# A change to a kernel

A Trainium2 kernel in raw Bass. Each change is traced through the code before it is run; then its result is given, and at the end why.

## The inputs

From the reference program:

~~~python
kernel_name = 'mk_decoder_preln_d1_seqx_r8_6ef2df'
~~~

The reference program's inputs, by name, type and shape:

~~~text
x: float32 [8, 256, 128]
ctx_1024: float32 [8, 1601, 128]
mask_Bx1x1xS2_ff0: float32 [8, 1, 1, 1601]
L0_attn_Wq: float32 [128, 128]
L0_attn_Wk: float32 [128, 128]
L0_attn_Wv: float32 [128, 128]
L0_attn_Wo: float32 [128, 128]
L0_attn_rel_emb: float32 [32, 16]
L0_xattn_cq_w: float32 [128, 128]
L0_xattn_cq_b: float32 [128]
L0_xattn_ck_w: float32 [128, 128]
L0_xattn_ck_b: float32 [128]
L0_xattn_cv_w: float32 [128, 128]
L0_xattn_cv_b: float32 [128]
L0_xattn_co_w: float32 [128, 128]
L0_xattn_co_b: float32 [128]
L0_xattn_co_g: float32 [128]
L0_xattn_co_be: float32 [128]
L0_xattn_sq_w: float32 [128, 128]
L0_xattn_sq_b: float32 [128]
L0_xattn_sk_w: float32 [128, 128]
L0_xattn_sk_b: float32 [128]
L0_xattn_sv_w: float32 [128, 128]
L0_xattn_sv_b: float32 [128]
L0_xattn_so_w: float32 [128, 128]
L0_xattn_so_b: float32 [128]
L0_xattn_so_g: float32 [128]
L0_xattn_so_be: float32 [128]
L0_xattn_fi_w: float32 [128, 512]
L0_xattn_fi_b: float32 [512]
L0_xattn_fo_w: float32 [512, 128]
L0_xattn_fo_b: float32 [128]
L0_xattn_fo_g: float32 [128]
L0_xattn_fo_be: float32 [128]
L0_ffn_w_gate: float32 [128, 8]
L0_ffn_w_gate_up: float32 [8, 128, 1024]
L0_ffn_w_down: float32 [8, 512, 128]
~~~

## The kernel

This version passes the check below. Parts that the changes do not touch are left out, as marked.

~~~python
import numpy as np
import concourse.bass as bass
from concourse import mybir
from contextlib import ExitStack
F32 = mybir.dt.float32
BF16 = mybir.dt.bfloat16
U32 = mybir.dt.uint32
ALU = mybir.AluOpType
ACT = mybir.ActivationFunctionType
AX = mybir.AxisListType
B, S, D = 8, 256, 128
H, HD = 16, 8
NCTX = 1601
TOK = B * S
NT = TOK // 128
QT = S // 128
PAIRS = H // 2
# ... lines 18 to 21 left out
SCALE = float(HD) ** -0.5
FF = 512
FT = FF // 128
E = 8
EPS = 1e-5
NBUCKET = 32
# ... lines 28 to 34 stand in the diff
    rel = np.arange(NREL) - (S - 1)
    bucket = (np.abs(rel)[:, None] >= starts[None, :]).sum(1) + np.where(rel > 0, NBUCKET // 2, 0)
    return (np.arange(NBUCKET)[:, None] == bucket[None, :]).astype(np.float32)
def head_selector():
    sel = np.zeros((128, 2 * (HD + 1)), np.float32)
    for c in range(4):
        for r in range(HD + 1):
            sel[32 * c + r, (HD + 1) * (c % 2) + r] = 1.0
    return sel
class Build:
    def __init__(self, nc, ins, out):
        self.nc, self.ins, self.out = nc, ins, out
        self.stack = ExitStack()
        self.names = 0
        self.sems = []
    def sb(self, name, shape, dt=F32, stack=None):
        self.names += 1
        return (stack or self.stack).enter_context(self.nc.sbuf_tensor(f"{name}_{self.names}", shape, dt))
    def sem(self, name, stack):
# ... lines 54 to 56 left out
        self.sems.append(self.nc.alloc_semaphore(f"{name}_{self.names}"))
# ... lines 58 to 62 left out
def allocate(k):
    nc = k.nc
    k.X = k.sb("X", [128, NT, D])
    k.Y = k.sb("Y", [128, NT, D])
    k.CA = k.sb("CA", [128, NT, D])
    k.XT = k.sb("XT", [128, TOK])
    k.WQK = k.sb("WQK", [128, 6, D])
# ... lines 70 to 73 left out
    k.COLS = k.sb("COLS", [128, 12])
    k.ID = k.sb("ID", [128, 128])
    k.IDB = k.sb("IDB", [128, 128], BF16)
    k.FLIP = k.sb("FLIP", [128, 128], BF16)
    k.SEL = k.sb("SEL", [128, 2 * (HD + 1)])
    k.STAT = k.sb("STAT", [128, NT, 6])
# ... lines 80 to 91 stand in the diff
    k.dV = dram("bias_queries", [H, NREL], BF16)
    k.dQ = [dram(f"q_parts{i}", [3, 2, HD, PAIRS, TOK], BF16) for i in range(3)]
    k.dK = [dram(f"k_parts{i}", [3, 2, HD, PAIRS, TOK], BF16) for i in range(3)]
    k.dC = dram("ctx_k_parts", [B, 2, 3, HD, PAIRS, NCTX], BF16)
    k.dMask = dram("mask_parts", [B, 3, NCTX], BF16)
ROW = {n: i for i, n in enumerate(["cv_b", "co_b", "co_g", "co_be", "sv_b", "so_b", "so_g", "so_be",
                                   "fo_b", "fo_g", "fo_be"])}
COL = {"cq": 0, "ck": 1, "sq": 2, "sk": 3, "fi": 4}
WQ = {"A": 0, "C": 2, "S": 4}
def permuted(ap):
    return ap.rearrange("a (p s d) -> a s d p", p=PAIRS, s=2)
def phase_setup(k):
    nc, I = k.nc, k.ins
    with ExitStack() as st:
# ... lines 106 to 115 left out
        mask = k.sb("mask", [B, NCTX], stack=st)
        mparts = k.sb("mparts", [B, 3, NCTX], BF16, stack=st)
# ... lines 118 to 153 left out
        def _(pl):
            pl.wait_ge(loaded, n_loads)
            nc.gpsimd.tensor_copy(mparts[:, 0, :], mask[:, :]).then_inc(pool, 1)
            pl.wait_ge(pool, 1)
            nc.gpsimd.tensor_tensor(mask[:, :], mask[:, :], mparts[:, 0, :], ALU.subtract).then_inc(pool, 1)
            pl.wait_ge(pool, 2)
            nc.gpsimd.tensor_copy(mparts[:, 1, :], mask[:, :]).then_inc(pool, 1)
            pl.wait_ge(pool, 3)
            nc.gpsimd.tensor_tensor(mparts[:, 2, :], mask[:, :], mparts[:, 1, :], ALU.subtract).then_inc(pool, 1)
        @block.vector
        def _(v):
# ... lines 165 to 170 left out
            nc.vector.tensor_copy(k.IDB[:, :], k.ID[:, :]).then_inc(dve, 1)
# ... lines 172 to 176 left out
            nc.vector.tensor_copy(f[:, :], k.RING[0][0:H, 0:NREL]).then_inc(dve, 1)
# ... lines 178 to 186 left out
            nc.vector.tensor_copy(fv[:, :], k.RING[1][0:H, 0:NREL]).then_inc(dve, 1)
# ... lines 188 to 212 left out
def phase_norm(k, src, dst, then_transpose=True):
    nc = k.nc
    with ExitStack() as st:
# ... lines 216 to 224 left out
        def _(v):
# ... lines 226 to 231 left out
            nc.vector.tensor_scalar(k.RSTD[:, :], k.MV[:, :, 1], EPS, None, ALU.add).then_inc(eps_added, 1)
# ... lines 233 to 237 left out
        def _(pl):
            pl.wait_ge(eps_added, 1)
# ... lines 240 to 248 left out
        def _(act):
            for g in range(NT // 4):
                act.wait_ge(turned, g + 1)
                nc.scalar.activation(k.XT[:, 512 * g:512 * (g + 1)], k.RING[g], ACT.Copy)
def split_parts(eng, ns, sem, base, parts, x):
    ns.tensor_copy(parts[0], x).then_inc(sem, 1)
    eng.wait_ge(sem, base + 1)
    ns.tensor_tensor(x, x, parts[0], ALU.subtract).then_inc(sem, 1)
    eng.wait_ge(sem, base + 2)
    ns.tensor_copy(parts[1], x).then_inc(sem, 1)
    eng.wait_ge(sem, base + 3)
    ns.tensor_tensor(parts[2], x, parts[1], ALU.subtract).then_inc(sem, 1)
def phase_projections(k, name, bq, bk, bv, keys):
    nc = k.nc
    wq, n = WQ[name], {"A": 0, "C": 1, "S": 2}[name]
    items = [("q", c) for c in range(4)] + ([("k", c) for c in range(4)] if keys else [])
    with ExitStack() as st:
        xf = k.sb("xf", [128, 2, 512], stack=st)
        parts = k.sb("parts", [128, 2, 3, TOK], BF16, stack=st)
# ... lines 268 to 272 left out
        stored = k.sem("stored", st)
        loaded = k.sem("loaded", st)
        v_taken = k.sem("v_taken", st)
        block = st.enter_context(nc.Block())
        @block.tensor
        def _(pe):
# ... lines 279 to 285 stand in the diff
                    t = 4 * g + j
                    last = nc.tensor.matmul(k.RING[g][:, 128 * j:128 * (j + 1)], k.XT[:, 128 * t:128 * (t + 1)],
                                            k.WVO[:, wq, :], start=True, stop=True)
                last.then_inc(v_ready, 1)
        @block.scalar
        def _(act):
            for i, (what, c) in enumerate(items):
                act.wait_ge(projected, i + 1)
# ... lines 294 to 300 stand in the diff
        def _(v):
            for i, (what, c) in enumerate(items):
                v.wait_ge(copied, i + 1)
                split_parts(v, nc.vector, split, 4 * i,
                            [parts[:, int(what == "k"), a, 512 * c:512 * (c + 1)] for a in range(3)], xf[:, i % 2, :])
            for g in range(NT // 4 if keys else 0):
                v.wait_ge(v_ready, g + 1)
                src = k.RING[g].rearrange("p (t d) -> p t d", t=4)
                if bv is None:
                    nc.vector.tensor_copy(k.VN[:, 4 * g:4 * g + 4, :], src)
                else:
                    nc.vector.tensor_tensor(k.VN[:, 4 * g:4 * g + 4, :], src,
                                            k.ROWS[:, bv:bv + 1, :].broadcast_to([128, 4, D]), ALU.add)
        @block.gpsimd
        def _(pl):
            if name == "A":
                nc.gpsimd.memset(k.QP[0:96, :, :, :], 0.0).then_inc(cleared, 1)
                nc.gpsimd.memset(k.QP[96:128, :, :, :], 1.0).then_inc(cleared, 1)
            if name == "C":
                nc.gpsimd.memset(k.QP[96:99, :, :, :], 0.0).then_inc(cleared, 1)
            if name != "C":
                nc.gpsimd.memset(k.KP[96:128, :, :], 0.0).then_inc(cleared, 1)
                pl.wait_ge(cleared, 3 if name == "A" else 1)
                nc.gpsimd.memset(k.KP[96:99, :, :], 1.0)
        @block.sync
        def _(sp):
            made = 0
            sides = [("q", k.dQ[n], k.QP)] + ([("k", k.dK[n], k.KP)] if keys else [])
            for j, (what, dram, _) in enumerate(sides):
                sp.wait_ge(split, 16 * (j + 1))
                for a in range(3):
                    sp.dma_start(dram.ap()[a].rearrange("s d p n -> (s d p) n"), parts[:, j, a, :]).then_inc(stored, 16)
# ... lines 333 to 345 left out
def phase_load_bias(k):
    nc = k.nc
    with ExitStack() as st:
# ... lines 349 to 352 left out
        block = st.enter_context(nc.Block())
        @block.sync
        def _(sp):
            for half in range(2):
                src = bass.AP(tensor=k.dV.ap().tensor, offset=half * H // 2 * NREL,
                              ap=[[1, 128], [NREL, H // 2], [1, BW]])
                sp.dma_start(flipped[half].rearrange("p (h c) -> p h c", h=H // 2), src).then_inc(loaded, 16)
            for a in range(3):
                src = bass.AP(tensor=k.dU.ap().tensor, offset=a * H * NREL, ap=[[1, 128], [NREL, H], [1, BW]])
# ... lines 362 to 364 left out
        def _(pe):
            pe.wait_ge(loaded, 80)
            for i, (half, a) in enumerate(pieces):
                if i >= 2:
                    pe.wait_ge(taken, i - 1)
                nc.tensor.matmul(k.RING[i % 2], k.FLIP[:, :], flipped[half][:, a:a + 512], start=True, stop=True).then_inc(turned, 1)
        @block.scalar
        def _(act):
            for i, (half, a) in enumerate(pieces):
# ... lines 374 to 425 stand in the diff
        JUNK = k.sb("JUNK", [128, 4, S], BF16, stack=st) if bias else None
        if cross:
            CN = k.sb("CN", [128, T, D], stack=st)
            CT = k.sb("CT", [128, T * 128], stack=st)
            KF = k.sb("KF", [128, 2, CW], stack=st)
            KPARTS = k.sb("KPARTS", [128, 3, N], BF16, stack=st)
        def sem(n):
            return k.sem(n, st)
        m_ready, m_read = sem("m_ready"), sem("m_read")
        neg_ready, max_split, m_turned, m_rows = sem("neg_ready"), sem("max_split"), sem("m_turned"), sem("m_rows")
        s_ready, exp_done, pv_done = sem("s_ready"), sem("exp_done"), sem("pv_done")
        o_read, sums_turned, rec_done, sums_done = sem("o_read"), sem("sums_turned"), sem("rec_done"), sem("sums_done")
        vp_ready, psum_cleared, vp_cleared = sem("vp_ready"), sem("psum_cleared"), sem("vp_cleared")
        vn_cleared = sem("vn_cleared")
        if cross:
            ctx_in, ctx_turned, ctx_t_taken = sem("ctx_in"), sem("ctx_turned"), sem("ctx_t_taken")
            k_made, k_taken, k_split, k_stored = sem("k_made"), sem("k_taken"), sem("k_split"), sem("k_stored")
            v_made, v_taken = sem("v_made"), sem("v_taken")
            kp_in = [sem(f"kp_in{p}") for p in range(PAIRS)]
        block = st.enter_context(nc.Block())
        def units(b, p, per, extra=0):
# ... lines 447 to 454 stand in the diff
        @block.tensor
        def _(pe):
            pe.sem_inc(pv_done, PV0)
            pe.sem_inc(m_turned, MT0)
            px_user = [None]
            def px_round(user):
                if px_user[0] is not None:
                    pe.wait_ge(*px_user[0])
                px_user[0] = user
            def keys(p, b, a, n, height=128):
                if cross:
# ... lines 466 to 492 stand in the diff
                if bias:
                    for a in range(3):
                        last = nc.tensor.matmul(bank[:, :], k.FLIP[:, :],
# ... lines 496 to 519 stand in the diff
                px_round((sums_done, units(b, p, 1, 1 + ONE)))
                for qt in range(QT):
                    last = nc.tensor.matmul(k.PX[:, 32 * qt:32 * qt + 2 * (HD + 1)],
                                            OT[:, p % 2, 128 * qt:128 * (qt + 1)], k.SEL[:, :], start=True, stop=True)
                last.then_inc(sums_turned, 1)
            def prepare(b, what, i):
                done = b * 4 + (i + 1)
                if what == "T":
                    if i == 0:
                        pe.wait_ge(ctx_in, b * 32 + 32)
                    px_round((ctx_t_taken, done))
                    for j, t in enumerate(fours[i]):
                        m = rows[t]
                        last = nc.tensor.transpose(k.PX[:, 128 * j:128 * j + m], CN[0:m, t, :], k.ID[0:m, 0:m])
                    last.then_inc(ctx_turned, 1)
                elif what == "K":
                    if i == 0:
                        pe.wait_ge(ctx_t_taken, b * 4 + 4)
                    px_round((k_taken, done))
                    a, w = chunks[i]
                    nc.tensor.matmul(k.PX[:, 0:w], k.WQK[:, WQ["C"] + 1, :], CT[:, a:a + w],
                                     start=True, stop=True).then_inc(k_made, 1)
                else:
                    px_round((v_taken, done))
                    for j, t in enumerate(fours[i]):
                        m = rows[t]
# ... lines 546 to 589 stand in the diff
                nc.scalar.copy(k.QP[ROW_M:ROW_M + 3, p, :, bass.ds(b * S, S)],
# ... lines 591 to 597 stand in the diff
                if what == "T":
                    act.wait_ge(ctx_turned, b * 4 + (i + 1))
                    w = min(512, N - 512 * i)
                    nc.scalar.copy(CT[:, 512 * i:512 * i + w], k.PX[:, 0:w]).then_inc(ctx_t_taken, 1)
                else:
                    act.wait_ge(k_made, b * 4 + (i + 1))
                    act.wait_ge(k_split, b * 16 + (4 * (i - 1) + SPLIT0))
# ... lines 605 to 629 stand in the diff
            v.sem_inc(sums_done, ONE)
            v.sem_inc(sums_turned, 1)
# ... lines 632 to 664 stand in the diff
                sums = k.PX[:, 0:32 * QT].rearrange("p (q c) -> p q c", q=QT)[:, :, 0:2 * (HD + 1)]
                sums = sums.rearrange("p q (s c) -> p q s c", s=2)
                nc.vector.reciprocal(REC[:, :, :], sums[:, :, :, HD]).then_inc(rec_done, 1)
                v.wait_ge(rec_done, units(b, p, 1, 1))
                out = k.CA[:, bass.ds(b * QT, QT), 16 * p:16 * (p + 1)].rearrange("p q (s c) -> p q s c", s=2)
                nc.vector.tensor_tensor(out, sums[:, :, :, 0:HD],
                                        REC[:, :, :].unsqueeze(3).broadcast_to([128, QT, 2, HD]),
                                        ALU.mult).then_inc(sums_done, 1)
            def take_values(b, i, first=False):
                v.wait_ge(v_made, b * 4 + (i + 1))
                if not first:
                    v.wait_ge(vp_ready, b * PAIRS)
                for j, t in enumerate(fours[i]):
                    m = rows[t]
# ... lines 679 to 709 stand in the diff
            if cross:
                pl.sem_inc(k_split, SPLIT0 - 4)
            nc.gpsimd.memset(VP[:, :, :, :, :], 1.0).then_inc(vp_cleared, 1)
            nc.gpsimd.memset(ZERO[:, :], 0.0).then_inc(vp_cleared, 1)
            def copy(out, x):
                zero = ZERO[:, :]
                while len(zero.shape) < len(x.shape):
                    zero = zero.unsqueeze(1)
# ... lines 718 to 725 stand in the diff
                pl.wait_ge(max_split, units(b, p, 4, 2 + SPLIT0))
                copy(parts[1], x).then_inc(max_split, 1)
                pl.wait_ge(max_split, units(b, p, 4, 3 + SPLIT0))
                nc.gpsimd.tensor_tensor(parts[2], x, parts[1], ALU.subtract).then_inc(max_split, 1)
            def split_keys(b, i):
                pl.wait_ge(k_taken, b * 4 + (i + 1))
                a, w = chunks[i]
                x, parts, done = KF[:, i % 2, 0:w], [KPARTS[:, j, a:a + w] for j in range(3)], SPLIT0 - 4 + 4 * i
                copy(parts[0], x).then_inc(k_split, 1)
                pl.wait_ge(k_split, b * 16 + (done + 1))
                nc.gpsimd.tensor_tensor(x, x, parts[0], ALU.subtract).then_inc(k_split, 1)
                pl.wait_ge(k_split, b * 16 + (done + 2))
                copy(parts[1], x).then_inc(k_split, 1)
                pl.wait_ge(k_split, b * 16 + (done + 3))
                nc.gpsimd.tensor_tensor(parts[2], x, parts[1], ALU.subtract).then_inc(k_split, 1)
            def place_values(b, p):
                if cross:
                    copy(VP[:, p, :, :, 0:HD], k.VN[:, 0:T, 16 * p:16 * (p + 1)].rearrange("p t (s c) -> p t s c", s=2)
                         ).then_inc(vp_ready, 1)
                else:
# ... lines 746 to 785 stand in the diff
                ctx = k.ins["ctx_1024"].rearrange("b n d -> (b n) d")
                dC = k.dC.ap().rearrange("b s a d p n -> (b s a d) p n")
                dM = k.dMask.ap().rearrange("b a n -> (b a) n")
                full = NCTX // 128
                def load_context(b):
                    sp.dma_start(CN[:, 0:full, :], ctx[bass.ds(b * NCTX, full * 128), :]
                                 .rearrange("(t p) d -> p t d", p=128)).then_inc(ctx_in, 16)
                    sp.dma_start(CN[0:rows[full], full, :],
                                 ctx[bass.ds(b * NCTX + full * 128, rows[full]), :]).then_inc(ctx_in, 16)
                def store_parts(b):
                    sp.wait_ge(k_split, b * 16 + (16 + SPLIT0 - 4))
                    for s in range(2):
                        for a in range(3):
                            r = (s * 3 + a) * HD
                            sp.dma_start(dC[bass.ds(b * 48 + r, HD), :, :].rearrange("d p n -> (d p) n"),
                                         KPARTS[64 * s:64 * (s + 1), a, :]).then_inc(k_stored, 16)
                    sp.wait_ge(k_stored, b * 96 + 96)
                def load_keys(b, p):
                    for s in range(2):
                        for t, parts in ((0, 3), (3, 2), (5, 1)):
                            r = HROWS * s + HD * t
                            sp.dma_start(k.KP[r:r + HD * parts, p, 0:N],
                                         dC[bass.ds(b * 48 + 24 * s, HD * parts), p, :]).then_inc(kp_in[p], 16)
                    sp.dma_start(k.KP[ROW_MASK:ROW_MASK + 3, p, 0:N], dM[bass.ds(b * 3, 3), :]).then_inc(kp_in[p], 16)
                load_context(0)
                store_parts(0)
                for p in range(PAIRS):
                    load_keys(0, p)
                with sp.Fori(0, LAST_BATCH) as b:
# ... lines 815 to 817 left out
                    for p in range(PAIRS):
                        sp.wait_ge(s_ready, units(b, p, T, T))
                        load_keys(b + 1, p)
def phase_output(k, o_weight, o_bias, residual, gain, beta, ffn=False):
    nc = k.nc
    with ExitStack() as st:
# ... lines 824 to 834 left out
        def _(pe):
            def front(g):
# ... lines 837 to 876 left out
        def _(act):
            for g in range(NG):
# ... lines 879 to 886 left out
                else:
# ... lines 888 to 890 left out
                    nc.scalar.copy(CT[:, g % 2, :], k.RING[g % 2]).then_inc(ca_taken, 1)
# ... lines 892 to 896 left out
        def _(v):
            for g in range(NG):
# ... lines 899 to 901 left out
                if gain is None:
                    nc.vector.tensor_tensor(k.X[:, four, :], ps, residual[:, four, :], ALU.add).then_inc(added, 1)
                    continue
                nc.vector.tensor_tensor(HS[:, four, :], ps, k.ROWS[:, o_bias:o_bias + 1, :].broadcast_to([128, 4, D]),
                                        ALU.add).then_inc(added, 1)
                v.wait_ge(added, g + 1)
                nc.vector.tensor_tensor(HS[:, four, :], HS[:, four, :], residual[:, four, :], ALU.add).then_inc(biased, 1)
# ... lines 909 to 911 left out
            if gain is not None:
# ... lines 913 to 916 left out
                nc.vector.tensor_scalar(k.RSTD[:, :], k.MV[:, :, 1], EPS, None, ALU.add).then_inc(eps_added, 1)
                v.wait_ge(rstd, 1)
                for g in range(NG):
# ... lines 920 to 928 left out
                    nc.vector.tensor_tensor(k.Y[:, four, :], HS[:, four, :],
                                            k.ROWS[:, beta:beta + 1, :].broadcast_to([128, 4, D]),
                                            ALU.add).then_inc(done, 1)
# ... lines 932 to 935 left out
        def _(pl):
            if gain is not None:
                pl.wait_ge(eps_added, 1)
                nc.gpsimd.tensor_tensor(k.RSTD[:, :], k.RSTD[:, :], k.HALF[:, :], ALU.pow).then_inc(rstd, 1)
def phase_experts(k):
    nc = k.nc
    CH = 4
    with ExitStack() as st:
# ... lines 944 to 958 left out
        logits, step, exp_done = k.sem("logits", st), k.sem("gate_step", st), k.sem("exp_done", st)
# ... lines 960 to 967 left out
        def _(sp):
            sp.dma_start(WG[:, :], k.ins["L0_ffn_w_gate"]).then_inc(small_in, 16)
            sp.dma_start(IOTA[:, :], k.ins["iota"]).then_inc(small_in, 16)
            def load(e, slot):
                sp.dma_start(WU[:, slot, :], gu[bass.ds(e * D, D), :]).then_inc(w_in[slot], 16)
                sp.dma_start(WD[:, slot, :, :],
                             dn[bass.ds(e * FF, FF), :].rearrange("(f p) n -> p f n", p=128)).then_inc(w_in[slot], 16)
            load(0, 0)
            load(1, 1)
            with sp.Fori(0, E // 2 - 1) as i:
                for slot in range(2):
                    sp.wait_ge(down, i * (2 * CH) + CH * (slot + 1))
                    load(i * 2 + (slot + 2), slot)
            sp.wait_ge(added, E * CH + Z)
            sp.dma_start(k.out.rearrange("b (q p) d -> p (b q) d", p=128), k.X[:, :, :]).then_inc(out_done, 16)
            sp.wait_ge(out_done, 16)
        @block.tensor
        def _(pe):
# ... lines 986 to 990 left out
            def up(e, slot, c):
                for f in range(FT):
# ... lines 993 to 997 left out
                    nc.tensor.matmul(k.RING[2 + f % 2], WU[:, slot, FF + 128 * f:FF + 128 * (f + 1)],
                                     k.XT[:, 512 * c:512 * (c + 1)], start=True, stop=True).then_inc(u_made, 1)
# ... lines 1000 to 1009 left out
            with pe.Fori(0, E // 2) as i:
                for slot in range(2):
                    e = i * 2 + slot
                    pe.wait_ge(w_in[slot], i * 32 + 32)
# ... lines 1014 to 1019 left out
        def _(act):
            act.sem_inc(silu_done, Z)
            act.wait_ge(step, 2)
            nc.scalar.activation(LG[:, :, :], LG[:, :, :], ACT.Exp).then_inc(exp_done, 1)
            with act.Fori(0, E) as e:
                for c in range(CH):
                    for f in range(FT):
# ... lines 1027 to 1029 left out
                        nc.scalar.activation(SI[:, f, :], k.RING[f % 2], ACT.Silu).then_inc(silu_done, 1)
        @block.vector
        def _(v):
# ... lines 1033 to 1035 left out
            def then(ins):
                n[0] += 1
                ins.then_inc(step, 1)
                v.wait_ge(step, n[0])
# ... lines 1040 to 1044 left out
            v.wait_ge(exp_done, 1)
# ... lines 1046 to 1094 left out
            k.QP = k.sb("QP", [128, PAIRS, 2, TOK], BF16, stack=st)
# ... lines 1096 to 1139 left out
~~~

## The check

Each version is built for the chip and then run in the instruction-level simulator with its race detector on. The run must end, and the outputs must be finite and agree with the reference within bounds. A version can fail by a data race, a semaphore race, a deadlock, NaN or inf, wrong values, a read of memory that it has not written, or a refusal by the build. The simulator fills memory that was never written with NaN and refuses most reads of bytes that still belong to an earlier tile.

## Change 1, to the kernel above

~~~diff
--- before.py
+++ after.py
@@ -28,7 +28,6 @@
 NREL = 2 * S - 1
 BW = S + 128
 CTX_TILES = (NCTX + 127) // 128
-CTX_SPLIT = (NCTX + 1) // 2
 LAST_BATCH = B - 1
 def one_hot_positions():
     starts = np.array([1, 2, 3, 4, 5, 6, 7, 8, 12, 16, 23, 32, 46, 64, 91])
@@ -80,12 +79,9 @@
     k.MV = k.sb("MV", [128, NT, 2])
     k.RSTD = k.sb("RSTD", [128, NT])
     k.HALF = k.sb("HALF", [128, NT])
-    k.PM = [k.stack.enter_context(nc.psum_tensor(f"PM{i}", [128, 1024], F32)) for i in range(2)]
-    k.PS = [k.stack.enter_context(nc.psum_tensor(f"PS{i}", [128, 512], F32)) for i in range(2)]
-    k.PO = k.stack.enter_context(nc.psum_tensor("PO", [128, 512], F32))
-    k.PX = k.stack.enter_context(nc.psum_tensor("PX", [128, 512], F32))
-    k.RING = [k.PM[0][:, 0:512], k.PM[0][:, 512:1024], k.PM[1][:, 0:512], k.PM[1][:, 512:1024],
-              k.PS[0][:, :], k.PS[1][:, :], k.PO[:, :], k.PX[:, :]]
+    k.BANK = [k.stack.enter_context(nc.psum_tensor(f"bank{i}", [128, 512], F32)) for i in range(8)]
+    k.RING = [bank[:, :] for bank in k.BANK]
+    k.PO, k.PX = k.BANK[6], k.BANK[7]
     def dram(name, shape, dt):
         return nc.dram_tensor(name, shape, dt, kind="Internal")
     k.dU = dram("bias_keys", [3, H, NREL], BF16)
@@ -279,7 +275,7 @@
             for i, (what, c) in enumerate(items):
                 if i >= 2:
                     pe.wait_ge(copied, i - 1)
-                nc.tensor.matmul(k.PS[i % 2][:, :], k.WQK[:, wq + (what == "k"), :], k.XT[:, 512 * c:512 * (c + 1)],
+                nc.tensor.matmul(k.RING[i % 2], k.WQK[:, wq + (what == "k"), :], k.XT[:, 512 * c:512 * (c + 1)],
                                  start=True, stop=True).then_inc(projected, 1)
             for g in range(NT // 4 if keys else 0):
                 for j in range(4):
@@ -294,7 +290,7 @@
                 if i >= 2:
                     act.wait_ge(split, 4 * (i - 1))
                 bias = (bq if what == "q" else bk)
-                nc.scalar.activation(xf[:, i % 2, :], k.PS[i % 2][:, :], ACT.Identity,
+                nc.scalar.activation(xf[:, i % 2, :], k.RING[i % 2], ACT.Identity,
                                      bias=k.COLS[:, bias:bias + 1] if bias is not None else 0.0,
                                      scale=SCALE if what == "q" else 1.0).then_inc(copied, 1)
         @block.vector
@@ -374,52 +370,57 @@
                 act.wait_ge(turned, i + 1)
                 o = half * (H // 2 * BW) + a
                 nc.scalar.copy(out[:, o:o + 512], k.RING[i % 2]).then_inc(taken, 1)
-def step_plan(p, last, T, G, cross, ahead):
-    grains = [] if last and p + ahead >= PAIRS else [("g", j) for j in range(G)]
-    rounds = [] if last and p == PAIRS - 1 else [("m", 0)]
-    if cross and not last and p in (1, 2, 3, 4, 5, 6):
-        i = (p - 1) // 2
-        rounds += [("TKV"[i], 2 * ((p - 1) % 2) + j) for j in range(2)]
-    plan, slots = [], T + 1
-    held = 1 if G < 4 else 2
-    front, back = grains[:len(grains) - held], grains[len(grains) - held:]
-    for i in range(slots):
-        if i < T:
-            plan.append(("s", i))
-        plan += rounds[len(rounds) * i // slots:len(rounds) * (i + 1) // slots] if T > 2 else []
-        if i >= 1:
-            plan.append(("v", i - 1))
-        plan += front[len(front) * i // slots:len(front) * (i + 1) // slots]
-    plan.append(("o", 0))
-    if T <= 2:
-        plan += rounds
-    plan += back
-    if grains:
-        plan.append(("neg", 0))
-    plan.append(("norm", 0))
-    return plan
+def ring_slot(i, size, period):
+    if i >= size:
+        return i % size, size
+    return i, i + period - max(n for n in range(period) if n % size == i)
+def cross_plan(p):
+    T, G, LEAD, HELD = CTX_TILES, 4 * QT * 2, 3, 3
+    rounds = {1: [("T", i, 0) for i in range(4)], 2: [("K", 0, 0), ("K", 1, 0)], 3: [("K", 2, 0), ("K", 3, 0)],
+              4: [("V", 0, 0), ("V", 1, 0)], 5: [("V", 2, 0), ("V", 3, 0)]}.get(p, [])
+    rounds = [("m", 0, 1)] + rounds
+    front = G - HELD
+    plan = []
+    for j in range(T):
+        t = j + LEAD
+        plan.append(("s", t % T, t // T))
+        if 3 <= j < 3 + 2 * len(rounds) and j % 2 == 1:
+            plan.append(rounds[(j - 3) // 2])
+        if j % 2 == 1 or j == T - 1:
+            plan.append(("v", j // 2, 0))
+        plan += [("g", g, 2) for g in range(front * j // T, front * (j + 1) // T)]
+    plan.append(("o", 0, 0))
+    plan += [("g", g, 2) for g in range(front, G)]
+    return plan + [("neg", 0, 2), ("norm", 0, 0)]
+def self_plan(p):
+    return [("norm", 0, 0), ("s", 0, 2), ("s", 1, 2), ("v", 0, 1), ("o", 0, 1), ("g", 0, 5), ("m", 0, 3), ("g", 1, 5),
+            ("neg", 0, 5)]
 def phase_attention(k, name):
     nc = k.nc
     cross, bias = name == "C", name == "A"
     T = CTX_TILES if cross else QT
     N = NCTX if cross else S
     rows = [min(128, N - 128 * t) for t in range(T)]
-    grains = ([(s, qt, a, e) for s in range(2) for qt in range(QT) for a, e in ((0, CTX_SPLIT), (CTX_SPLIT, N))]
+    CW = (NCTX + 3) // 4
+    chunks = [(c * CW, min(CW, N - c * CW)) for c in range(4)]
+    grains = ([(s, qt, a, w) for s in range(2) for qt in range(QT) for a, w in chunks]
               if cross else [(s, None, 0, N) for s in range(2)])
     G = len(grains)
-    AHEAD = 2
-    CW = (NCTX + 3) // 4
-    chunks = [(c * CW, min(CW, N - c * CW)) for c in range(4)]
+    NV = (T + 1) // 2
+    NP = 8 if cross else 4
+    GRAIN_BANKS, SCORE_BANKS = k.BANK[0:3], k.BANK[3:6]
+    VALUES_AHEAD = 0 if cross else 1
+    EARLY = 2 if cross else 5
     fours = [list(range(t, min(t + 4, T))) for t in range(0, T, 4)]
     LOADS = 7
-    EXP0, PV0, READ0, ONE, SPLIT0, MT0 = 2, 4, 2, 1, 8, 2
+    EXP0, PV0, READ0, ONE, SPLIT0, MT0 = 8, 8, 8, 1, 16, 4
     with ExitStack() as st:
         VP = k.sb("VP", [128, PAIRS, T, 2, HD + 1], stack=st)
-        PT = k.XT[:, :].rearrange("p (r n) -> p r n", r=4)
+        PT = k.sb("PT", [128, NP, 2 * S], stack=st) if cross else k.XT[:, :].rearrange("p (r n) -> p r n", r=NP)
         OT = k.sb("OT", [128, 2, S], stack=st)
-        MG = k.sb("MG", [128, 2, 4, 2], stack=st)
-        MN = k.sb("MN", [128, 2, 4], stack=st)
-        MP = k.sb("MP", [128, 2, 4, 3], BF16, stack=st)
+        MG = k.sb("MG", [128, 4, 4, 4], stack=st)
+        MN = k.sb("MN", [128, 4, 4], stack=st)
+        MP = k.sb("MP", [128, 4, 4, 3], BF16, stack=st)
         REC = k.sb("REC", [128, QT, 2], stack=st)
         TOUCH = k.sb("TOUCH", [1, 8], stack=st)
         ZERO = k.sb("ZERO", [128, 1], stack=st)
@@ -447,8 +448,23 @@
             return b * (PAIRS * per) + (p * per + extra)
         def shift(b, p, by):
             return (b, p + by) if p + by < PAIRS else (b + 1, p + by - PAIRS)
-        def plan(p, last):
-            return step_plan(p, last, T, G, cross, AHEAD)
+        def plan(b, p, last):
+            items = []
+            for what, i, ahead in (cross_plan(p) if cross else self_plan(p)):
+                if what in ("T", "K", "V"):
+                    if not last:
+                        items.append((what, i, b + 1, None))
+                elif p + ahead >= 0 and not (last and p + ahead >= PAIRS):
+                    items.append((what, i, *shift(b, p, ahead)))
+            return items
+        def all_steps(eng, step):
+            for p in range(-EARLY, 0):
+                step(0, p, False)
+            with eng.Fori(0, LAST_BATCH) as b:
+                for p in range(PAIRS):
+                    step(b, p, False)
+            for p in range(PAIRS):
+                step(LAST_BATCH, p, True)
         first_rounds = [("T", i) for i in range(4)] + [("K", i) for i in range(4)] + [("V", i) for i in range(4)]
         if not cross:
             first_rounds = []
@@ -466,27 +482,27 @@
                     return k.KP[0:height, p, a:a + n]
                 return k.KP[0:height, p, bass.ds(b * S + a, n)]
             def grain(b, p, g):
-                s, qt, a, e = grains[g]
-                pe.wait_ge(m_read, units(b, p, G, g - 1 + READ0))
+                s, qt, a, w = grains[g]
+                slot, ago = ring_slot(p * G + g, 3, PAIRS * G)
+                bank = GRAIN_BANKS[slot]
+                pe.wait_ge(m_read, units(b, p, G, g - ago + 1 + READ0))
                 if cross:
                     if g == 0:
                         pe.wait_ge(kp_in[p], b * (16 * LOADS) + 16 * LOADS)
-                    for c in range(a, e, 512):
-                        w = min(512, e - c)
-                        last = nc.tensor.matmul(k.PM[g % 2][:, c - a:c - a + w],
-                                                k.QP[:, p, s, bass.ds(b * S + 128 * qt, 128)],
-                                                keys(p, b, c, w), start=True, stop=True)
+                    last = nc.tensor.matmul(bank[:, 0:w], k.QP[:, p, s, bass.ds(b * S + 128 * qt, 128)],
+                                            keys(p, b, a, w), start=True, stop=True)
                 else:
                     for qt in range(QT):
-                        last = nc.tensor.matmul(k.PM[g % 2][:, S * qt:S * (qt + 1)],
+                        last = nc.tensor.matmul(bank[:, S * qt:S * (qt + 1)],
                                                 k.QP[0:ROW_M, p, s, bass.ds(b * S + 128 * qt, 128)],
                                                 keys(p, b, 0, S, ROW_M), start=True, stop=True)
                 last.then_inc(m_ready, 1)
             def score_tile(b, p, t):
                 if t == 0:
                     pe.wait_ge(m_rows, units(b, p, 1, 1))
-                pe.wait_ge(exp_done, units(b, p, T, t - 1 + EXP0))
-                bank = k.PS[(p * T + t) % 2]
+                slot, ago = ring_slot(p * T + t, 3, PAIRS * T)
+                bank = SCORE_BANKS[slot]
+                pe.wait_ge(exp_done, units(b, p, T, t - ago + 1 + EXP0))
                 n = rows[t]
                 last = nc.tensor.matmul(bank[0:n, :], keys(p, b, 128 * t, n),
                                         k.QP[:, p, :, bass.ds(b * S, S)], start=True, stop=not bias)
@@ -496,24 +512,25 @@
                                                 k.U[:, a, 2 * p:2 * p + 2, 128 - 128 * t:128 - 128 * t + S],
                                                 start=False, stop=(a == 2))
                 last.then_inc(s_ready, 1)
-            def values(b, p, t):
-                pe.wait_ge(exp_done, units(b, p, T, t + 1 + EXP0))
-                if t == 0:
+            def values(b, p, i):
+                tiles = [t for t in (2 * i, 2 * i + 1) if t < T]
+                pe.wait_ge(exp_done, units(b, p, T, tiles[-1] + 1 + EXP0))
+                if i == 0:
                     pe.wait_ge(o_read, units(b, p, 1, ONE))
                     pe.wait_ge(vp_ready, units(b, p, 1, 1))
-                n = rows[t]
-                for s in range(2):
-                    c = 2 * (t % 2) + s
-                    last = nc.tensor.matmul(k.PO[32 * c:32 * c + HD + 1, 0:S], VP[0:n, p, t, s, :],
-                                            PT[0:n, (p * T + t) % 4, S * s:S * (s + 1)],
-                                            start=(t < 2), stop=(t >= T - 2), skip_group_check=True)
+                for t in tiles:
+                    for s in range(2):
+                        c = 2 * (t % 2) + s
+                        last = nc.tensor.matmul(k.PO[32 * c:32 * c + HD + 1, 0:S], VP[0:rows[t], p, t, s, :],
+                                                PT[0:rows[t], (p * T + t) % NP, S * s:S * (s + 1)],
+                                                start=(t < 2), stop=(t >= T - 2), skip_group_check=True)
                 last.then_inc(pv_done, 1)
             def max_rows(b, p):
                 pe.wait_ge(max_split, units(b, p, 4, 4 + SPLIT0))
                 px_round((m_rows, units(b, p, 1, 1)))
                 out = k.PX[:, :].bitcast(BF16)
                 for j in range(4):
-                    last = nc.tensor.transpose(out[96:99, 128 * j:128 * (j + 1)], MP[:, p % 2, j, :], k.IDB[:, :])
+                    last = nc.tensor.transpose(out[96:99, 128 * j:128 * (j + 1)], MP[:, p % 4, j, :], k.IDB[:, :])
                 last.then_inc(m_turned, 1)
             def head_sums(b, p):
                 pe.wait_ge(o_read, units(b, p, 1, 1 + ONE))
@@ -546,44 +563,31 @@
                         last = nc.tensor.matmul(k.PX[0:m, 128 * j:128 * (j + 1)], CT[:, 128 * t:128 * t + m],
                                                 k.WVO[:, WQ["C"], :], start=True, stop=True)
                     last.then_inc(v_made, 1)
+            run = {"s": score_tile, "v": values, "g": grain, "m": lambda b, p, i: max_rows(b, p),
+                   "norm": lambda b, p, i: head_sums(b, p)}
             def step(b, p, last):
-                for what, i in plan(p, last):
-                    if what == "s":
-                        score_tile(b, p, i)
-                    elif what == "v":
-                        values(b, p, i)
-                    elif what == "g":
-                        grain(*shift(b, p, AHEAD), i)
-                    elif what == "m":
-                        max_rows(*shift(b, p, 1))
-                    elif what == "norm":
-                        head_sums(b, p)
+                if p == 0:
+                    px_user[0] = ((sums_done, units(b, 0, 1, ONE)) if cross else (m_rows, units(b, 2, 1, 1)))
+                for what, i, ub, up in plan(b, p, last):
+                    if what in run:
+                        run[what](ub, up, i)
                     elif what in ("T", "K", "V"):
-                        prepare(b + 1, what, i)
+                        prepare(ub, what, i)
             pe.wait_ge(psum_cleared, 2)
             for what, i in first_rounds:
                 prepare(0, what, i)
-            for u in range(AHEAD):
-                for g in range(G):
-                    grain(0, u, g)
-            max_rows(0, 0)
-            with pe.Fori(0, LAST_BATCH) as b:
-                px_user[0] = (sums_done, units(b, 0, 1, ONE))
-                for p in range(PAIRS):
-                    step(b, p, False)
-            for p in range(PAIRS):
-                if p == 0:
-                    px_user[0] = (sums_done, units(LAST_BATCH, 0, 1, ONE))
-                step(LAST_BATCH, p, True)
+            all_steps(pe, step)
         @block.scalar
         def _(act):
             act.sem_inc(exp_done, EXP0)
             act.sem_inc(o_read, ONE)
             def exponentials(b, p, t):
                 act.wait_ge(s_ready, units(b, p, T, t + 1))
-                act.wait_ge(pv_done, units(b, p, T, t - 3 + PV0))
+                unit, tile = divmod(p * T + t - NP, T)
+                act.wait_ge(pv_done, b * (PAIRS * NV) + (unit * NV + tile // 2 + 1 + PV0))
                 n = rows[t]
-                nc.scalar.activation(PT[0:n, (p * T + t) % 4, :], k.PS[(p * T + t) % 2][0:n, :],
+                nc.scalar.activation(PT[0:n, (p * T + t) % NP, :],
+                                     SCORE_BANKS[ring_slot(p * T + t, 3, PAIRS * T)[0]][0:n, :],
                                      ACT.Exp).then_inc(exp_done, 1)
             def place_maxima(b, p):
                 act.wait_ge(m_turned, units(b, p, 1, 1 + MT0))
@@ -591,7 +595,7 @@
                                k.PX[:, :].bitcast(BF16)[ROW_M:ROW_M + 3, 0:2 * S].rearrange("r (s n) -> r s n", s=2)
                                ).then_inc(m_rows, 1)
             def read_sums(b, p):
-                act.wait_ge(pv_done, units(b, p, T, T + PV0))
+                act.wait_ge(pv_done, units(b, p, NV, NV + PV0))
                 act.wait_ge(sums_turned, units(b, p, 1, 0) + 1)
                 nc.scalar.copy(OT[:, p % 2, :], k.PO[:, 0:S]).then_inc(o_read, 1)
             def take(b, what, i):
@@ -605,25 +609,17 @@
                     a, w = chunks[i]
                     nc.scalar.activation(KF[:, i % 2, 0:w], k.PX[:, 0:w], ACT.Identity,
                                          bias=k.COLS[:, COL["ck"]:COL["ck"] + 1]).then_inc(k_taken, 1)
+            run = {"s": exponentials, "m": lambda b, p, i: place_maxima(b, p), "o": lambda b, p, i: read_sums(b, p)}
             def step(b, p, last):
-                for what, i in plan(p, last):
-                    if what == "s":
-                        exponentials(b, p, i)
-                    elif what == "m":
-                        place_maxima(*shift(b, p, 1))
-                    elif what == "o":
-                        read_sums(b, p)
+                for what, i, ub, up in plan(b, p, last):
+                    if what in run:
+                        run[what](ub, up, i)
                     elif what in ("T", "K"):
-                        take(b + 1, what, i)
+                        take(ub, what, i)
             for what, i in first_rounds:
                 if what != "V":
                     take(0, what, i)
-            place_maxima(0, 0)
-            with act.Fori(0, LAST_BATCH) as b:
-                for p in range(PAIRS):
-                    step(b, p, False)
-            for p in range(PAIRS):
-                step(LAST_BATCH, p, True)
+            all_steps(act, step)
         @block.vector
         def _(v):
             v.sem_inc(m_read, READ0)
@@ -632,33 +628,33 @@
             nc.vector.memset(k.PO[:, :], 0.0).then_inc(psum_cleared, 1)
             nc.vector.memset(k.PX[:, :], 0.0).then_inc(psum_cleared, 1)
             def maxima(b, p, g):
-                s, qt, a, e = grains[g]
-                if not cross and g == 0:
-                    v.wait_ge(max_split, units(b, p, 4, SPLIT0 - 4))
+                s, qt, a, w = grains[g]
+                bank = GRAIN_BANKS[ring_slot(p * G + g, 3, PAIRS * G)[0]]
+                if g == 0:
+                    v.wait_ge(max_split, units(b, p, 4, SPLIT0 - 12))
                 v.wait_ge(m_ready, units(b, p, G, g + 1))
                 if cross:
-                    nc.vector.tensor_reduce(MG[:, p % 2, 2 * s + qt, g % 2:g % 2 + 1], k.PM[g % 2][:, 0:e - a],
+                    nc.vector.tensor_reduce(MG[:, p % 4, 2 * s + qt, g % 4:g % 4 + 1], bank[:, 0:w],
                                             AX.X, ALU.max).then_inc(m_read, 1)
                 elif bias:
                     nc.vector.memset(TOUCH[0:1, 2 * (p % 4) + g:2 * (p % 4) + g + 1], 0.0)
                     for q in range(QT):
                         last = nc.vector.tensor_tensor_reduce(
-                            out=JUNK[:, 2 * s + q, :], in0=k.PM[g % 2][:, S * q:S * (q + 1)],
+                            out=JUNK[:, 2 * s + q, :], in0=bank[:, S * q:S * (q + 1)],
                             in1=k.UQ[:, 2 * p + s, 128 - 128 * q:128 - 128 * q + S], scale=1.0, scalar=-3.0e38,
-                            op0=ALU.add, op1=ALU.max, accum_out=MG[:, p % 2, 2 * s + q, 0:1])
+                            op0=ALU.add, op1=ALU.max, accum_out=MG[:, p % 4, 2 * s + q, 0:1])
                     last.then_inc(m_read, 1)
                 else:
-                    nc.vector.tensor_reduce(MG[:, p % 2, 2 * s:2 * s + 2, 0],
-                                            k.PM[g % 2][:, 0:2 * S].rearrange("p (q n) -> p q n", q=2),
+                    nc.vector.tensor_reduce(MG[:, p % 4, 2 * s:2 * s + 2, 0],
+                                            bank[:, :].rearrange("p (q n) -> p q n", q=2),
                                             AX.X, ALU.max).then_inc(m_read, 1)
             def negate(b, p):
                 v.wait_ge(m_read, units(b, p, G, G + READ0))
-                v.wait_ge(max_split, units(b, p, 4, SPLIT0 - 4))
                 if cross:
-                    nc.vector.tensor_reduce(MN[:, p % 2, :], MG[:, p % 2, :, :], AX.X, ALU.max,
+                    nc.vector.tensor_reduce(MN[:, p % 4, :], MG[:, p % 4, :, :], AX.X, ALU.max,
                                             negate=True).then_inc(neg_ready, 1)
                 else:
-                    nc.vector.tensor_scalar(MN[:, p % 2, :], MG[:, p % 2, :, 0], -1.0, None,
+                    nc.vector.tensor_scalar(MN[:, p % 4, :], MG[:, p % 4, :, 0], -1.0, None,
                                             ALU.mult).then_inc(neg_ready, 1)
             def divide(b, p):
                 v.wait_ge(sums_turned, units(b, p, 1, 1 + 1))
@@ -679,31 +675,20 @@
                     last = nc.vector.tensor_tensor(k.VN[0:m, t, :], k.PX[0:m, 128 * j:128 * (j + 1)],
                                                    k.ROWS[0:m, ROW["cv_b"], :], ALU.add)
                 last.then_inc(v_taken, 1)
+            run = {"g": maxima, "neg": lambda b, p, i: negate(b, p), "norm": lambda b, p, i: divide(b, p)}
             def step(b, p, last):
-                for what, i in plan(p, last):
-                    if what == "g":
-                        maxima(*shift(b, p, AHEAD), i)
-                    elif what == "neg":
-                        negate(*shift(b, p, AHEAD))
-                    elif what == "norm":
-                        divide(b, p)
+                for what, i, ub, up in plan(b, p, last):
+                    if what in run:
+                        run[what](ub, up, i)
                     elif what == "V":
-                        take_values(b + 1, i)
+                        take_values(ub, i)
             if cross:
                 nc.vector.memset(k.VN[:, :, :], 0.0).then_inc(vn_cleared, 1)
                 v.wait_ge(vn_cleared, 1)
                 for what, i in first_rounds:
                     if what == "V":
                         take_values(0, i, first=True)
-            for u in range(AHEAD):
-                for g in range(G):
-                    maxima(0, u, g)
-                negate(0, u)
-            with v.Fori(0, LAST_BATCH) as b:
-                for p in range(PAIRS):
-                    step(b, p, False)
-            for p in range(PAIRS):
-                step(LAST_BATCH, p, True)
+            all_steps(v, step)
         @block.gpsimd
         def _(pl):
             pl.sem_inc(max_split, SPLIT0)
@@ -718,8 +703,8 @@
                 return nc.gpsimd.tensor_tensor(out, x, zero.broadcast_to(list(x.shape)), ALU.add)
             def split_maxima(b, p):
                 pl.wait_ge(neg_ready, units(b, p, 1, 1))
-                pl.wait_ge(m_turned, units(b, p, 1, MT0 - 1))
-                x, parts = MN[:, p % 2, :], [MP[:, p % 2, :, a] for a in range(3)]
+                pl.wait_ge(m_turned, units(b, p, 1, MT0 - 3))
+                x, parts = MN[:, p % 4, :], [MP[:, p % 4, :, a] for a in range(3)]
                 copy(parts[0], x).then_inc(max_split, 1)
                 pl.wait_ge(max_split, units(b, p, 4, 1 + SPLIT0))
                 nc.gpsimd.tensor_tensor(x, x, parts[0], ALU.subtract).then_inc(max_split, 1)
@@ -746,40 +731,34 @@
                     src = k.VN[:, bass.ds(b * QT, QT), 16 * p:16 * (p + 1)].rearrange("p t (s c) -> p t s c", s=2)
                     nc.gpsimd.tensor_copy(VP[:, p, :, :, 0:HD], src).then_inc(vp_ready, 1)
             def step(b, p, last):
-                if p == 0:
-                    if last is not None:
-                        pl.wait_ge(pv_done, units(b, 0, T, PV0))
-                        if cross:
-                            pl.wait_ge(v_taken, b * 4 + 4)
-                        place_values(b, PAIRS - 1)
-                if p == PAIRS - 1 and not last:
+                if p == PAIRS - 1 - VALUES_AHEAD and not last:
                     if cross:
                         pl.wait_ge(v_taken, b * 4 + 8)
-                    pl.wait_ge(pv_done, units(b, p, T, PV0))
+                    pl.wait_ge(pv_done, units(b, PAIRS - 2, NV, NV + PV0))
                     for slot in range(PAIRS - 1):
                         place_values(b + 1, slot)
-                for what, i in plan(p, last):
+                if cross and p == 0:
+                    pl.wait_ge(pv_done, units(b, 0, NV, PV0))
+                    place_values(b, PAIRS - 1)
+                if not cross and p == PAIRS - 1 and not last:
+                    pl.wait_ge(pv_done, units(b, PAIRS - 1, NV, NV + PV0))
+                    place_values(b + 1, PAIRS - 1)
+                for what, i, ub, up in plan(b, p, last):
                     if what == "K":
                         if i == 0:
                             pl.wait_ge(k_stored, b * 96 + 96)
-                        split_keys(b + 1, i)
+                        split_keys(ub, i)
                     elif what == "neg":
-                        split_maxima(*shift(b, p, AHEAD))
+                        split_maxima(ub, up)
             pl.wait_ge(vp_cleared, 2)
             for what, i in first_rounds:
                 if what == "K":
                     split_keys(0, i)
             if cross:
                 pl.wait_ge(v_taken, 4)
-            for slot in range(PAIRS - 1):
+            for slot in range(PAIRS - 1 if cross else PAIRS):
                 place_values(0, slot)
-            for u in range(AHEAD):
-                split_maxima(0, u)
-            with pl.Fori(0, LAST_BATCH) as b:
-                for p in range(PAIRS):
-                    step(b, p, False)
-            for p in range(PAIRS):
-                step(LAST_BATCH, p, True)
+            all_steps(pl, step)
         if cross:
             @block.sync
             def _(sp):
~~~

### Trace

1. The hunks, in order.
 - Constants: `CTX_SPLIT` goes.
 - `allocate`: `PM`, `PS`, `PO` and `PX` become eight one-bank tensors `k.BANK`. `k.RING[i]` is bank i; `PO` and `PX` are banks 6 and 7.
 - `phase_projections`, tensor: the q/k output moves from `k.PS[i % 2]` to `k.RING[i % 2]`.
 - `phase_projections`, scalar: the read moves likewise.
 - Plans: `step_plan` becomes `cross_plan`, `self_plan` and `ring_slot`. `PT` gets its own buffer in cross; `MG`, `MN` and `MP` go to four slots; the initial semaphore values change.
 - `plan` and `all_steps`: prologue steps run from `-EARLY`.
 - Tensor: grains use banks 0-2, scores banks 3-5, and values go in pairs of tiles.
 - Scalar, vector, pool: they follow the new slots, and place VP with `VALUES_AHEAD`.

2. Bank renaming. Formerly `k.RING[0..3]` were the halves of `PM[0]` and `PM[1]`, and `PS[0]`, `PS[1]` were `RING[4]`, `RING[5]`. The new list keeps eight tensors of 512 F32, one 2 KiB bank each, so the total of 16 KiB per partition is unchanged. Users that name only `RING` see the same sequence of banks. The users whose bank number changes are the q/k projections: from 4 and 5 to 0 and 1.

3. Does any other user of banks 0 and 1 run in that block? The tensor queue, after its q/k loop, runs `for g in range(NT // 4 if keys else 0)` and writes `k.RING[g][:, 128 * j:128 * (j + 1)]`. NT = 2048/128 = 16, so g = 0, 1, 2, 3. Value groups 0 and 1 now use the same banks as the q/k projections; before, they used banks disjoint from `PS`.

4. First trips with `keys` true, eight items. Item 0 goes to bank 0 and item 1 to bank 1. Item 2 waits `copied` >= 1, so the ScalarE read of item 0 is over before bank 0 is rewritten. Middle trip: item 5 (bank 1) waits `copied` >= 4, which covers item 3 in bank 1. Within the q/k loop the ring of two is sound.

5. Last trips. Item 6 writes bank 0 after `copied` >= 5, and item 7 writes bank 1 after `copied` >= 6. The value 6 means that items 0 to 5 have been read. Next on the same queue is g = 0, j = 0: a matmul with `start=True` into bank 0. The hunk prints the join whole: the matmul with `.then_inc(projected, 1)`, then `for g`, `for j`, and below it `t = 4 * g + j` and the value matmul. No wait stands between them.

6. Is the read of item 6 finished by then through another path? ScalarE does `act.wait_ge(projected, i + 1)`, that is 7, then `act.wait_ge(split, 4 * (i - 1))`, that is 20, and then reads `k.RING[0]` whole into `xf`. Its increment takes `copied` to 7. TensorE has waited only for 6, and the value matmul carries no wait on `copied`, `split` or anything else. `v_ready` is incremented by the value group and read by VectorE, so it holds nothing back. The read of bank 0 for item 6 and the value write into bank 0 are unordered. The same holds for item 7 in bank 1 against g = 1, where `copied` would have to reach 8.

7. Could timing hide it? The copy of item 6 additionally needs `split` >= 20, five full splits by VectorE, so it tends to run late while TensorE goes straight on. The value matmul can land before the copy or during it. The Trainium skill's page on PSUM says that a TensorE write and a ScalarE read of one bank and quadrant at once raise `PSUM_COLLISION`, and that the hardware does not arbitrate; bank and quadrant must be guarded by semaphores. Both accesses cover all 128 partitions.

8. Does the loop run for some phase? `items` gives "k" entries only with `keys`, and `sides` stores `k.dK[n]` only then. The `if name != "C"` branch prepares `KP` for A and S, and self attention's `place_values` takes `k.VN` from this loop. The call lines are left out, but self attention has no other printed source of K or V, so `keys` holds for A and S. The projections must feed the attention of their own phase, so the fault is met ahead of that attention code.

9. Score and grain rings. Cross: period 8 * 13 = 104 scores in three banks. `ring_slot(0, 3, 104)` gives slot 0 and ago 104 - 102 = 2, and its wait is `exp_done` >= 104b + 0 - 2 + 1 + 8 = 104b + 7. The previous batch's tile 102 is its 103rd exponential, bringing the count to 104(b-1) + 103 + 8 = 104b + 7. It matches. Index 2 has ago 106 - 101 = 5, index 3 has ago 3. Self scores have period 16: index 0 has ago 1, indices 1 and 2 have ago 4. Grains, with periods 128 and 16, follow the same formula with `READ0` = 8.

10. `PT` in cross: 8 slots, 104 divisible by 8. At p = 0, t = 0, divmod(-8, 13) is (-1, 5), so the wait is -7 + 2 + 1 + 8 = 4, met by the initial 8. At p = 1, t = 0, index 13 - 8 = 5 is tile 5 of unit 0, value pair 2: the wait is 11, which is 8 plus three pairs. It closes. Cross value pair i is at j = 2i + 1, and its later tile was scored at j = 2i - 2; the last, pair 6, is at j = 12 with tile 12 scored at j = 9.

11. Prologue. Cross p = -2 emits grains and `neg` for unit 0; p = -1 emits `m` for unit 0 at j = 3, then scores 0, 1, 2 at j = 10, 11, 12, plus grains of unit 1. `m` finds `max_split` from the earlier `neg`. Self begins at p = -5 with grains of unit 0, reaches `m` at p = -3 and scores at p = -2. At p = 0 the self `px_user` is `m_rows` of unit 2, the `m` of step -1. No cycle shows there.

12. Four-slot maxima. `split_maxima` waits `m_turned` >= u + 1 with `MT0` = 4, so u - 3 real transposes: unit u - 4 has been read out of `MP`. `maxima` waits `max_split` >= 4u + 4 with 16 initial, so unit u - 4 has been split. Both match p % 4.

13. Space: cross `PT` adds 8 * 512 * 4 = 16 KiB per partition. Several allocations are left out, so the total cannot be formed; a refusal is not shown by the printed lines.

14. Weighing. The attention rewrite holds where traced. The certain fault is in the projections: item 6's ScalarE read of bank 0 and item 7's read of bank 1 are not ordered against value groups 0 and 1, on any schedule. The values might be corrupted too, but the race detector meets the unordered pair first. The forecast is a data race in PSUM.

Verdict before the run: it fails with a data race (chance of passing: 4 in 100).

### Result

The version failed with a data race.

~~~text
PsumBankConflict: PSUM bank conflict (core 0): Activation READ(bank0) and the earlier PE WRITE(bank0) both use PSUM bank 0, partitions 0-31, and nothing orders them: the earlier instruction is PE instruction #42 and engine Activation is only synchronized with PE instructions through #37.
Prior Instruction I-342 :  PE Matmult out=[dt.float32@bank0_set+384:[[512, 128], [1, 128]]] in=[dt.float32@WVO_6_set:[[768, 128], [1, 128]], dt.float32@XT_4_set+384:[[2048, 128], [1, 128]]] start_tensor_calc=True stop_tensor_calc=True tile_size=(128, 128) tile_position=(0, 0)  update:S[v_ready_54]++1
Current Instruction I-375 : ACT Activation wait:S[split_53]>=20 out=[dt.float32@xf_49_set:[[1024, 128], [1, 512]]] in=[dt.float32@bank0_set:[[512, 128], [1, 512]], 0, 1, 0] func=ActivationFunctionType.Identity  update:S[copied_52]++1
~~~

## Trying a fix

Steps 5 and 6 found it. I-375, waiting for `split` >= 20, is item 6's ScalarE read of bank 0; I-342, at column 384, is value group 0's j = 3 matmul. The repair gives q/k projections banks disjoint from value banks 0 to 3: `RING[4]` and `RING[5]`.

~~~diff
--- before.py
+++ after.py
@@ -276,5 +276,5 @@
                 if i >= 2:
                     pe.wait_ge(copied, i - 1)
-                nc.tensor.matmul(k.RING[i % 2], k.WQK[:, wq + (what == "k"), :], k.XT[:, 512 * c:512 * (c + 1)],
+                nc.tensor.matmul(k.RING[4 + i % 2], k.WQK[:, wq + (what == "k"), :], k.XT[:, 512 * c:512 * (c + 1)],
                                  start=True, stop=True).then_inc(projected, 1)
             for g in range(NT // 4 if keys else 0):
@@ -291,5 +291,5 @@
                     act.wait_ge(split, 4 * (i - 1))
                 bias = (bq if what == "q" else bk)
-                nc.scalar.activation(xf[:, i % 2, :], k.RING[i % 2], ACT.Identity,
+                nc.scalar.activation(xf[:, i % 2, :], k.RING[4 + i % 2], ACT.Identity,
                                      bias=k.COLS[:, bias:bias + 1] if bias is not None else 0.0,
                                      scale=SCALE if what == "q" else 1.0).then_inc(copied, 1)
~~~

Items alternate between banks 4 and 5, already guarded by `copied`, while value groups use banks 0 to 3. Both item 6 against group 0 and item 7 against group 1 are separated. No count or allocation changes. The first failure hid the attention rewrite, whose rings, prologue and four-slot waits balance where printed; cross `PT` adds 16 KiB per partition, and the left-out sync lines might hold a second fault. Passing is likely. Chance of passing: 84 in 100.

The patched version passed the check.

The pass confirms that the two projection lines were the fault that stopped the run, and the left-out sync lines brought no second one. The patch cures it without a new wait, so TensorE may still start the value groups before the last q/k items are copied. It gives up only the change's move of the projections to banks 0 and 1; the attention rewrite stays. The patched version was not run on a chip.

## Why change 1 failed

The Trainium skill's page on PSUM decides the case: accesses by two engines are to be guarded by bank and quadrant, since the hardware does not arbitrate. Before the change no wait stood there either; separate banks, `RING[4]` and `RING[5]` for the projections, protected these lines. A chip would be harmed: the unheld value matmul can overwrite item 6 before it is copied, or collide with the read.

The trace in hindsight. The forecast before the first run was right, and steps 5 and 6 decided it. The message confirms the pair in bank 0; it says nothing of item 7 and group 1 in bank 1, which the code shows to stand alike.

Step 2 is false where it gives the q/k projections as the users whose bank number changes: the grains move from banks 0-3 to 0-2 and the scores from banks 4 and 5 to 3-5, as step 1 lists for the new version. The forecast does not rest on it.

Step 8 inferred that `keys` holds, since the call lines are left out; the message, showing a value matmul against item 6's read, settles it for the phase that failed. Step 13 left space open; the patched version passed with the same buffers, so that doubt closes. Its pass also shows that the simulator found no fault in the rings, maxima slots and prologue of steps 9 to 12.

To carry over. When PSUM buffers are renamed onto a shared list of banks, list every other user of the new banks in the same block, and check that the last reads of the first loop are waited for before the next loop writes there.
